# A change to a kernel

A Trainium2 kernel in raw Bass. Each change is traced through the code before it is run; then its result is given, and at the end why.

## The inputs

From the reference program:

~~~python
kernel_name = 'mk_vit_tower_d1_tok_img768_r4_e442e7'
~~~

The reference program's inputs, by name, type and shape:

~~~text
x: float32 [64, 3, 224, 224]
L0_tok_W: float32 [192, 768]
L0_tok_b: float32 [192]
L0_attn_qkv_w: float32 [576, 192]
L0_attn_qkv_b: float32 [576]
L0_attn_ln_g: float32 [192]
L0_attn_ln_b: float32 [192]
L0_ffn_W1: float32 [8, 768, 192]
L0_ffn_b1: float32 [8, 768]
L0_ffn_W2: float32 [8, 192, 768]
L0_ffn_b2: float32 [8, 192]
L0_ffn_Wr1: float32 [192, 192]
L0_ffn_br1: float32 [192]
L0_ffn_Wr2: float32 [8, 192]
L0_ffn_br2: float32 [8]
~~~

## The kernel

This version passes the check below. Parts that the changes do not touch are left out, as marked.

~~~python
from contextlib import ExitStack
import concourse.bass as bass
from concourse import mybir
F32 = mybir.dt.float32
F16 = mybir.dt.float16
BF16 = mybir.dt.bfloat16
U32 = mybir.dt.uint32
I32 = mybir.dt.int32
U16 = mybir.dt.uint16
ALU = mybir.AluOpType
ACT = mybir.ActivationFunctionType
AX = mybir.AxisListType
P = 128
IMAGES = 64
TOKENS = 196
DIM = 192
HI = DIM - P
# ... lines 18 to 20 left out
HEAD_DIM = 16
# ... lines 22 to 39 left out
W_SCALE = 2.0 ** 10
# ... lines 41 to 46 left out
EXPERTS = 8
HIDDEN = 768
FCH = HIDDEN // P
# ... lines 50 to 54 left out
TJ = T // P
# ... lines 56 to 59 left out
TAIL = 8
ROW = XROW + 16
PART = HIDDEN // 2
# ... lines 63 to 69 stand in the diff
MID = 4
MID_PS = 3
RING = 8
SELECT = EXPERTS
# ... lines 74 to 78 left out
HOT = 3
GATE_BLOCKS = 3
def wait(eng, sem, value):
    if not isinstance(value, int) or value > 0:
        eng.wait_ge(sem, value)
# ... lines 84 to 94 left out
        self.before = body + (k // STEPS) // 2
# ... lines 96 to 101 left out
        self.before = body + k // 2
class Router:
    def __init__(self, nc, ctx):
        def sb(name, shape, dt=F32):
            return ctx.enter_context(nc.sbuf_tensor(name, shape, dt))
# ... lines 107 to 114 left out
        self.before = sb("before", [P, P], BF16)
# ... lines 116 to 129 left out
def attention_phase(nc, x_t, w_tok, w_qk_a, w_qk_b, w_v_a, w_v_b, b_tok, b_qk, b_v, ln_cols, row_consts, ident_in,
# ... lines 131 to 133 left out
    with ctx:
        def sb(name, shape, dt=F32):
            return ctx.enter_context(nc.sbuf_tensor(name, shape, dt))
        def ps(name, shape, dt=F32):
            return ctx.enter_context(nc.psum_tensor(name, shape, dt))
        def sem(name):
            return ctx.enter_context(nc.semaphore(name))
# ... lines 141 to 198 left out
        blank = sb("blank", [P, ROW], U16)
# ... lines 200 to 205 left out
        rstd_n = sb("rstd_n", [HALF, TILES])
        shift_n = sb("shift_n", [HALF, TILES])
        xn_n = sb("xn_n", [HALF, TILES, DIM])
# ... lines 209 to 222 stand in the diff
        m_bank = ps("m_bank", [P, 512])
        p_bank = [ps(f"p_bank{i}", [P, 512]) for i in range(2)]
        back_tr = m_bank[0:HALF, 0:2 * P].rearrange("p (u h d) -> p u h d", u=2, h=HG)
        max_tr = m_bank[:, 2 * P:512].bitcast(F16).rearrange("p (u n) -> p u n", u=2)
        W1_PACK = pack[:, 0:W1_COLS].bitcast(F16).rearrange("p (b f) -> p b f", b=5)
# ... lines 228 to 230 left out
        consts_set = sem("consts_set")
# ... lines 232 to 291 left out
        w_hi_ready = sem("w_hi_ready")
# ... lines 293 to 296 left out
        bias_zeroed = sem("bias_zeroed")
        bias_stored = sem("bias_stored")
        SMALL = [(wr1_stage[0][:], wr1_a), (wr1_stage[1][0:HI], wr1_b), (wr1_stage[1][HI:P], wr1_a[0:HI]),
                 (wr1_stage[2][0:HI], wr1_a[HI:P]), (wr1_stage[2][HI:P], wr1_b), (router.br1[:], br1),
# ... lines 301 to 307 stand in the diff
            for hh in range(HG):
                at = which * HI + hh * HEAD_DIM
                LOADS.append((bqk[at:at + HEAD_DIM], b_qk[hh * ROWS:hh * ROWS + HEAD_DIM]))
# ... lines 311 to 321 left out
        SCALES = 4
        CONSTS = SCALES + 12 + 3 + 12
        block = ctx.enter_context(nc.Block())
        @block.sync
        def _(sp):
# ... lines 327 to 332 left out
            def store_parts(pr, low):
                if pr.there:
                    sp.wait_ge((plain_hi_ready, plain_lo_ready)[low], pr.u + 1)
                    sp.wait_ge((tilde_hi_ready, tilde_lo_ready)[low], pr.u + 1)
                    sp.dma_start(stack_parts[low], (qk_hi, qk_lo)[low][:].rearrange("p r b n -> p (r b n)")
                                 ).then_inc(parts_stored[low], 16)
            def stack(pr, low, g):
                if pr.there:
                    sp.wait_ge(parts_stored[low], 16 * (pr.u + 1))
# ... lines 342 to 346 left out
            def rows(dram, pr):
                return dram[bass.ds(pr.u, 1)].rearrange("o c p e -> p (o c) e")
            def store_h(pr):
                if pr.there:
                    sp.wait_ge(h_ready, 2 * pr.u + 2)
                    sp.dma_start(rows(total_rows, pr), h_buf[:]).then_inc(h_stored, 16)
            def load_h(pr):
                if pr.there:
                    sp.wait_ge(h_stored, 16 * (pr.u + 1))
                    sp.dma_start(h_in[:], rows(total_rows, pr)).then_inc(h_loaded, 16)
            def store_y(pr):
                if pr.there:
                    sp.wait_ge(y_ready, pr.u + 1)
                    sp.dma_start(rows(total_rows, pr), att[pr.q][:]).then_inc(y_stored[pr.q], 16)
            def store_rows(pr):
                if pr.there:
                    sp.wait_ge(row_lo_ready, pr.u + 1)
                    sp.dma_start(rows(split_rows, pr), row[pr.q][:]).then_inc(row_stored[pr.q], 16)
            def load_part(body, which):
# ... lines 366 to 369 left out
                for dst, src in (((stage[0][:], part(w1_a, 0, P)), (stage[1][0:HI], part(w1_b, 0, HI)),
                                  (stage[1][HI:P], part(w1_a, 0, HI))),
                                 ((stage[2][0:HI], part(w1_a, HI, P)), (stage[2][HI:P], part(w1_b, HI, P)),
                                  (stage_2[:], w2.rearrange("p e (t c) n -> p (e t) (c n)", t=2)[:, bass.ds(body, 1)]
                                   .rearrange("p o n -> p (o n)"))))[which]:
                    sp.dma_start(dst, src).then_inc(stage_in, 16)
            def store_part(body):
                sp.wait_ge(part_ready, 3 * body + 3)
                out = packed[bass.ds(body, 1)].rearrange("o p n -> (o p) n")
                sp.dma_start(out[:, 0:4 * PART], pack[:, 0:4 * PART]).then_inc(pack_stored, 16)
                sp.dma_start(out[0:HI, 4 * PART:W1_COLS], pack[0:HI, 4 * PART:W1_COLS]).then_inc(pack_stored, 16)
                sp.dma_start(out[:, W1_COLS:PACK - BIAS_COLS], pack[:, W1_COLS:]).then_inc(pack_stored, 16)
            def load_small(half):
                few = len(SMALL) // 2
                for dst, src in (SMALL[:few], SMALL[few:])[half]:
                    sp.dma_start(dst, src).then_inc(small_in, 16)
                if half:
                    sp.dma_start(b1_rows[:], b1).then_inc(bias_in, 16)
                    sp.dma_start(b2_rows[:], b2[0:EXPERTS]).then_inc(bias_in, 16)
            def blank_memory(n):
                if n == 0:
                    sp.wait_ge(setup_n, 1)
                if n < EXPERTS:
# ... lines 393 to 415 stand in the diff
                    sp.dma_start(wtok[:], w_tok).then_inc(wtok_in, 16)
                    load_x(Pair(0, 0, 0))
# ... lines 418 to 422 left out
                    for low in range(2):
                        store_parts(Pair(0, 0, 0), low)
                    for g in range(GROUPS):
                        for low in range(2):
                            stack(Pair(0, 0, 0), low, g)
# ... lines 428 to 474 left out
        def _(pe):
# ... lines 476 to 502 left out
            def transpose_xn(pr, n):
                if pr.there:
# ... lines 505 to 507 left out
                    for c in range(TILES):
                        last = nc.tensor.transpose(bank[:, c * HALF:(c + 1) * HALF], xn[:, c, n, :],
# ... lines 510 to 524 left out
            def project_v(pr, im, tiles):
# ... lines 526 to 532 left out
                if pr.there:
                    for c in tiles:
# ... lines 535 to 541 left out
                        last = nc.tensor.matmul(out, x_b[:, tokens], wv_bl[:], start=False, stop=True)
                    if c == 1:
                        last.then_inc(p_ready[im], 1)
            def transpose_back(st):
                if st.there:
# ... lines 547 to 549 left out
                    for u in range(2):
                        last = nc.tensor.transpose(m_bank[0:HALF, u * P:(u + 1) * P],
# ... lines 552 to 556 left out
            def scores(st, heads):
                if st.there:
# ... lines 559 to 561 left out
                    for hh in heads:
                        head = HG * st.group + hh
                        wait(pe, max_ready, HG * st.s + hh - 1)
                        for u in range(2):
                            last = nc.tensor.matmul(s_bank[hh % 2][0:HALF, u, 0:TOKENS],
# ... lines 567 to 570 left out
            def scores_less_max(st, heads):
                if st.there:
                    if heads[0] == 0:
                        pe.wait_ge(max_rows_ready, st.s + 1)
                    for hh in heads:
                        head = HG * st.group + hh
                        wait(pe, probs_ready, HG * st.s + hh - 1)
                        for v in range(2):
                            out = t_bank[hh % 2][0:HALF, v, 0:TOKENS]
                            last = nc.tensor.matmul(out, k_stack[st.q][:, head, head_cols(st, v)],
                                                    q_stack[st.q][:, head, head_cols(st)], start=True, stop=True)
                        last.then_inc(t_ready, 1)
            def mix(st):
                if st.there:
# ... lines 585 to 588 left out
                    for v in range(2):
                        for hh in range(HG):
                            last = nc.tensor.matmul(o_bank[32 * hh:32 * hh + 32, 0:TOKENS],
# ... lines 592 to 594 left out
            def transpose_max(st):
                if st.there:
                    pe.wait_ge(max_parts_ready, st.s + 1)
                    wait(pe, att_ready, st.s - 2)
                    for u in range(2):
                        last = nc.tensor.transpose(max_tr[:, u, 0:HALF], max_parts[st.odd][:, u, :],
# ... lines 601 to 664 left out
        def _(dve):
# ... lines 666 to 684 left out
            for i in range(2):
                nc.vector.memset(v_buf[i][:, :, :, HEAD_DIM:HEAD_DIM + 1], 1.0).then_inc(consts_set, 1)
            dve.wait_ge(weights_in, 16 * len(LOADS))
            nc.vector.tensor_scalar(bqk_scaled[0:HI], bqk[0:HI, 0:GROUPS], plain_scale[0:HI, 0:1], None, ALU.mult
                                    ).then_inc(consts_set, 1)
            nc.vector.tensor_copy(bqk_scaled[HI:P], bqk[HI:P, GROUPS:2 * GROUPS]).then_inc(consts_set, 1)
            nc.vector.tensor_copy(ident16[:], ident[:]).then_inc(consts_set, 1)
# ... lines 692 to 695 left out
            for whole, high in ((wqk_a, wqk_ah), (wqk_b, wqk_bh)):
                for which in range(2):
                    nc.vector.tensor_copy(blocks(high[:])[:, which], single(whole[:])[:, which]).then_inc(consts_set, 1)
            nc.vector.tensor_copy(wv_ah[:], wv_a[:]).then_inc(consts_set, 1)
            nc.vector.tensor_copy(wv_bh[:], wv_b[:]).then_inc(consts_set, 1)
            dve.wait_ge(consts_set, CONSTS - 6)
            for whole, high, low, n in ((wqk_a, wqk_ah, wqk_al, P), (wqk_b, wqk_bh, wqk_bl, HI)):
                for which in range(2):
                    nc.vector.tensor_tensor(blocks(low[0:n])[:, which], single(whole[0:n])[:, which],
                                            blocks(high[0:n])[:, which], ALU.subtract).then_inc(consts_set, 1)
            nc.vector.tensor_tensor(wv_al[:], wv_a[:], wv_ah[:], ALU.subtract).then_inc(consts_set, 1)
            nc.vector.tensor_tensor(wv_bl[0:HI], wv_b[0:HI], wv_bh[0:HI], ALU.subtract).then_inc(consts_set, 1)
            def set_up_rows():
                nc.vector.memset(blank[:], 0).then_inc(setup_n, 1)
# ... lines 710 to 712 left out
            def prepare_router():
                nc.vector.memset(router.wr1[:], 0.0).then_inc(wr1_split, 1)
                nc.vector.memset(router.wr2[1][HI:P], 0.0).then_inc(wr1_split, 1)
                dve.wait_ge(small_in, 16 * len(SMALL))
                dve.wait_ge(wr1_split, 2)
                for i in range(3):
                    nc.vector.tensor_scalar(router.wr1[:, i, 0:DIM], wr1_stage[i][:], W_SCALE, None, ALU.mult
# ... lines 720 to 723 left out
                nc.vector.scalar_tensor_tensor(router.wr1[:, 3, 0:DIM], wr1_stage[0][:], W_SCALE,
                                               router.wr1[:, 0, 0:DIM], ALU.mult, ALU.subtract).then_inc(wr1_split, 1)
                nc.vector.scalar_tensor_tensor(router.wr1[0:HI, 4, 0:DIM], wr1_stage[1][0:HI], W_SCALE,
                                               router.wr1[0:HI, 1, 0:DIM], ALU.mult, ALU.subtract
                                               ).then_inc(wr1_split, 1)
                nc.vector.tensor_copy(router.carry[:], router.first_slot[:]).then_inc(wr1_split, 1)
            def split_biases():
                def op(ins, n):
# ... lines 732 to 746 stand in the diff
                                               ALU.subtract).then_inc(part_ready, 1)
                nc.vector.scalar_tensor_tensor(W1_PACK[0:HI, 4], stage[1][0:HI], W_SCALE, W1_PACK[0:HI, 1], ALU.mult,
                                               ALU.subtract).then_inc(part_ready, 1)
# ... lines 750 to 788 left out
            def take_h(pr, half):
                if pr.there:
                    dve.wait_ge(p_ready[half], patch_uses(pr.u, half))
# ... lines 792 to 911 left out
        def _(act):
            def high_patches(pr, tile):
                if pr.there:
# ... lines 915 to 918 left out
                    cols = slice(tile * HALF, (tile + 1) * HALF)
# ... lines 920 to 951 left out
            def copy_max_rows(st):
                if st.there:
# ... lines 954 to 956 left out
                    cols = slice(st.image * TOKENS, (st.image + 1) * TOKENS)
# ... lines 958 to 966 left out
            def split_high(pr):
                if pr.there:
# ... lines 969 to 971 left out
                    nc.scalar.copy(x_b[:], xt_b[:]).then_inc(x_high, 1)
# ... lines 973 to 983 left out
            def take_high_plain(pr):
                if pr.there:
# ... lines 986 to 989 left out
                    nc.scalar.copy(qk_hi[:, 0], padded[:, :, 1:TOKENS + 1]).then_inc(plain_hi_ready, 1)
# ... lines 991 to 1006 left out
            def high_rows(pr):
                if pr.there:
                    act.wait_ge(xn_n_ready, TILES * (pr.u + 1))
                    wait(act, row_stored[pr.q], 16 * pr.before)
                    nc.scalar.copy(row[pr.q][:, :, 0:DIM], xn_n[:]).then_inc(row_hi_ready, 1)
            def high_part(body, which):
                if which == 0:
                    act.wait_ge(stage_in, 16 * 6 * body + 16 * 6)
                    wait(act, pack_stored, 16 * 3 * body)
                    for i in range(3):
# ... lines 1017 to 1023 stand in the diff
                    take_xt_b(pr)
                    split_high(pr)
# ... lines 1026 to 1064 left out
        def _(pool):
# ... lines 1066 to 1076 left out
            def layernorm(pr):
                if pr.there:
                    pool.wait_ge(h_ready, 2 * (pr.u + 1))
                    nc.gpsimd.tensor_tensor(centred[:], h_buf[:], meanvar[:, :, 0:1].to_broadcast([HALF, TILES, DIM]),
                                            ALU.subtract).then_inc(centred_ready, 1)
# ... lines 1082 to 1088 left out
            def split_patches(pr, tiles):
                if pr.there:
                    for tile in tiles:
                        cols = slice(tile * HALF, (tile + 1) * HALF)
                        pool.wait_ge(x_hi_ready, TILES * pr.u + tile + 1)
                        nc.gpsimd.tensor_tensor(x_lo[:, :, cols], x_buf[pr.q][:, :, cols], x_hi[:, :, cols],
                                                ALU.subtract).then_inc(x_lo_ready[tile // 2], 1)
# ... lines 1096 to 1101 left out
            def sum_rows(pr):
                if pr.there:
                    pool.wait_ge(att_ready, (pr.u + 1) * STEPS)
                    pool.wait_ge(h_loaded, 16 * (pr.u + 1))
                    nc.gpsimd.tensor_tensor(att[pr.q][:], att[pr.q][:], h_in[:], ALU.add).then_inc(y_ready, 1)
            def inverse_deviation_n(pr):
                if pr.there:
                    pool.wait_ge(meanvar_n_ready, TILES * (pr.u + 1))
                    nc.gpsimd.tensor_tensor(var_n[:], meanvar_n[:, :, 1], eps_n[:], ALU.add).then_inc(var_n_ready, 1)
# ... lines 1111 to 1117 left out
            def low_rows(pr):
                if pr.there:
                    pool.wait_ge(row_hi_ready, pr.u + 1)
                    wait(pool, row_stored[pr.q], 16 * pr.before)
                    nc.gpsimd.tensor_tensor(row[pr.q][:, :, DIM:XROW], xn_n[:], row[pr.q][:, :, 0:DIM], ALU.subtract
# ... lines 1123 to 1129 stand in the diff
                if kk == -FILL:
                    first, second = Pair(0, 0, 0), Pair(0, 0, 1)
                    split_patches(first, (0, 1, 2, 3))
                    split_patches(second, (0, 1))
                    pool.wait_ge(consts_set, CONSTS)
# ... lines 1135 to 1168 left out
def expert_phase(nc, packed, slots, total_rows, split_rows, router):
    ctx = ExitStack()
    with ctx:
        def sb(name, shape, dt=F32):
            return ctx.enter_context(nc.sbuf_tensor(name, shape, dt))
        def ps(name, shape, dt=F32):
# ... lines 1175 to 1181 stand in the diff
        rh = [sb(f"rh{i}", [P, 2, GT]) for i in range(2)]
        score = sb("score", [P, GTILES, EXPERTS])
        top = sb("top", [P, GTILES, 8])
# ... lines 1185 to 1246 left out
        above = sb("above", [P, REST, TJ])
        below = sb("below", [P, REST, TJ])
        valid = sb("valid", [P, REST, TJ])
# ... lines 1250 to 1256 stand in the diff
        gate_m = sb("gate_m", [P, TJ])
        gate_sum = sb("gate_sum", [P, TJ])
        gate = [sb(f"gate{i}", [P, TJ]) for i in range(2)]
        kept = sb("kept", [P, TJ], I32)
        dest = [sb(f"dest{i}", [P, TJ], I32) for i in range(2)]
# ... lines 1262 to 1267 stand in the diff
        r_bank = ps("r_bank", [P, 2, GT])
        small_bank = ps("small_bank", [P, 512])
# ... lines 1270 to 1272 left out
        consts_set = sem("consts_set2")
# ... lines 1274 to 1290 left out
        w_in = [sem(f"w_in{i}") for i in range(DEEP)]
        xT_in = [sem(f"xT_in{i}") for i in range(DEEP)]
        tail_in = [sem(f"tail_in{i}") for i in range(DEEP)]
# ... lines 1294 to 1296 left out
        mh_ready = sem("mh_ready")
        ml_ready = sem("ml_ready")
# ... lines 1299 to 1309 stand in the diff
        PICK = 10
        TILES_KNOWN = 25
# ... lines 1312 to 1320 left out
        def tile_there(i):
            return 0 <= i < NT
        block = ctx.enter_context(nc.Block())
        @block.sync
        def _(sp):
# ... lines 1326 to 1331 left out
            def load_tile(i):
                q = i % DEEP
# ... lines 1334 to 1336 left out
                    sp.wait_ge(plan, TILES_KNOWN)
                e = sp.value_load(expert_i[0:1, i:i + 1], min_val=0, max_val=EXPERTS - 1)
# ... lines 1339 to 1344 stand in the diff
                    for g in range(SELECT - 1):
                        sp.wait_ge(sent[g], SENT)
                last = i + SELECT - 1
                if last < FGROUPS:
                    sp.wait_ge(sent[last % RING], SENT * (last // RING + 1))
                sp.dma_start_transpose(xT[q][:].bitcast(U16), slots[bass.ds(at, T), 0:XROW]).then_inc(xT_in[q], 16)
                wait(sp, gate_step, gate_steps(i - DEEP + 1))
                wait(sp, added, 16 * TJ * (i - DEEP + 1))
                sp.dma_start(tail[q][:], slots[bass.ds(at, T), XROW:XROW + TAIL].rearrange("(j p) c -> p j c", p=P)
# ... lines 1354 to 1356 left out
            for it in range(ITERATIONS):
                load_rows(it + AHEAD)
                if tile_there(it - SELECT):
                    load_tile(it - SELECT)
            sp.wait_ge(added, 16 * TJ * NT)
        @block.tensor
        def _(pe):
            def transpose_rows(g):
                if group_there(g):
                    pe.wait_ge(rows_in[g % RING], 16 * (g // RING + 1))
                    wait(pe, xt_ready, g)
                    for b in range(3):
                        for j in range(GTILES):
                            last = nc.tensor.transpose(x_bank[:, b, j * P:(j + 1) * P],
                                                       row[g % RING][:, j, b * P:(b + 1) * P], router.ident16[:])
                    last.then_inc(xt_ps_ready, 1)
            def router_hidden(g):
                if group_there(g):
                    pe.wait_ge(xt_ready, g + 1)
                    wait(pe, rh_ready, 2 * g)
                    for n in range(2):
                        for b, x in enumerate((0, 1, 2, 0, 1)):
                            last = nc.tensor.matmul(r_bank[:, n, :], router.wr1[:, b, n * P:(n + 1) * P],
                                                    xt[g % 2][:, x, :], start=(b == 0), stop=(b == 4))
                    last.then_inc(r1_ready, 1)
            def router_scores(g):
                if group_there(g):
# ... lines 1384 to 1386 left out
                    for j in range(GTILES):
                        cols = slice(j * P, (j + 1) * P)
                        nc.tensor.matmul(score_ps[:, j, :], rh[g % 2][:, 0, cols], router.wr2[0][:], start=True,
                                         stop=False)
                        last = nc.tensor.matmul(score_ps[:, j, :], rh[g % 2][:, 1, cols], router.wr2[1][:], start=False,
                                                stop=True)
                    last.then_inc(score_ps_ready, 1)
# ... lines 1394 to 1404 left out
            def list_others(e):
                if 0 <= e < EXPERTS:
                    pe.wait_ge(placed, PLACE * FGROUPS)
                    pe.wait_ge(hot_ready, e + 1)
                    for b in range(SPARE_TILES):
                        last = nc.tensor.matmul(spare_ps[:, e, :], hot[e % HOT][:, b, :], listed[:, b, e, :],
                                                start=(b == 0), stop=(b == SPARE_TILES - 1))
                    last.then_inc(spares_ready, 1)
            def hidden(n):
                i, c = n // FCH, n % FCH
                q = i % DEEP
                if c == 0:
                    pe.wait_ge(w_in[q], 16 * (i // DEEP + 1))
                    pe.wait_ge(xT_in[q], 16 * (i // DEEP + 1))
                wait(pe, ml_ready, n - MID_PS + 1)
                o = mid_bank[n % MID_PS][:]
                def w(b, k=P):
                    at = b * PART + (c % PCHUNKS) * P
                    return wst[q][0:k, c // PCHUNKS, at:at + P].bitcast(F16)
# ... lines 1424 to 1429 left out
                nc.tensor.matmul(o, w(4, HI + 3), xe[q][:], start=False, stop=True).then_inc(mid_ready, 1)
            def project(n):
# ... lines 1432 to 1455 stand in the diff
                router_hidden(it)
                count(it - 1)
# ... lines 1458 to 1460 left out
            pe.wait_ge(consts_set, CONSTS)
            for it in range(COMPUTE, ITERATIONS + 1):
                for c in range(FCH):
                    n = FCH * (it - COMPUTE) + c
                    if 0 <= n < FCH * NT:
# ... lines 1466 to 1474 left out
                    list_others(FCH * (it - FULL - SELECT) + c - LAG)
                    if 0 <= n - LAG < FCH * NT:
                        project(n - LAG)
        @block.vector
# ... lines 1479 to 1492 stand in the diff
                    dve.wait_ge(score_ps_ready, g + 1)
                    nc.vector.tensor_tensor(score[:], score_ps, router.br2[:], ALU.add).then_inc(routed, 1)
# ... lines 1495 to 1499 left out
                    nc.vector.tensor_tensor(gap[q][:], top[:, :, 1], top[:, :, 0], ALU.subtract).then_inc(routed, 1)
# ... lines 1501 to 1509 left out
                    nc.vector.tensor_tensor(onehot[q][:], ids[:].unsqueeze(1).unsqueeze(1).to_broadcast(shape),
                                            top_id[:].unsqueeze(3).to_broadcast(shape), ALU.is_equal).then_inc(routed, 1)
# ... lines 1512 to 1712 left out
            def take_low_mid(n):
                dve.wait_ge(mh_ready, n + 1)
                wait(dve, used, n - MID + 1)
                nc.vector.scalar_tensor_tensor(ml[n % MID][:], mid_bank[n % MID_PS][:], 0.0, mh[n % MID][:],
                                               ALU.max, ALU.subtract).then_inc(ml_ready, 1)
            def tile_gates(i):
                q = i % 2
                words = tail[i % DEEP][:].rearrange("p j c -> p (j c)").bitcast(F32).rearrange("p (j c) -> p j c", j=TJ)
                token = tail[i % DEEP][:].rearrange("p j c -> p (j c)").bitcast(I32).rearrange("p (j c) -> p j c", j=TJ)
                base = gate_steps(i)
                dve.wait_ge(tail_in[i % DEEP], 16 * (i // DEEP + 1))
# ... lines 1724 to 1727 left out
                if i >= FULL:
# ... lines 1729 to 1731 left out
                    wait(dve, added, 16 * TJ * (i - 1))
                    nc.vector.tensor_tensor(dest[q][:], kept[:], instead[:, i - FULL, :], ALU.bitwise_or
                                            ).then_inc(gate_step, 1)
                    nc.vector.tensor_tensor(gate_sum[:], gate_m[:], words[:, :, 3], ALU.add).then_inc(gate_step, 1)
                    dve.wait_ge(gate_step, base + 4)
                    nc.vector.tensor_tensor(gate[q][:], gate_sum[:], valid[:, i - FULL, :], ALU.mult
                                            ).then_inc(gate_step, 1)
                else:
                    dve.wait_ge(gate_step, base + 1)
# ... lines 1741 to 1752 stand in the diff
                    if tile_there(i):
                        take_low_mid(FCH * i + c)
                    if c == 0:
                        gates(it - 1)
                    elif c == 1:
                        if tile_there(i - 1):
                            evict(i - 1)
# ... lines 1760 to 1764 left out
                    elif c == 4:
                        if tile_there(i):
# ... lines 1767 to 1777 left out
        def _(act):
            def take_xt(g):
                if group_there(g):
                    act.wait_ge(xt_ps_ready, g + 1)
                    wait(act, r1_ready, g - 1)
                    nc.scalar.copy(xt[g % 2][:], x_bank).then_inc(xt_ready, 1)
            def router_relu(g):
                if group_there(g):
                    act.wait_ge(r1_ready, g + 1)
                    wait(act, score_ps_ready, g - 1)
                    for n in range(2):
                        nc.scalar.activation(rh[g % 2][:, n, :], r_bank[:, n, :], ACT.Relu, bias=router.br1[:, n:n + 1],
                                             scale=1.0 / W_SCALE).then_inc(rh_ready, 1)
# ... lines 1791 to 1796 left out
            def copy_edge(i):
                if tile_there(i):
                    q = i % DEEP
                    act.wait_ge(xT_in[q], 16 * (i // DEEP + 1))
                    wait(act, used, FCH * (i - DEEP + 1))
                    nc.scalar.copy(xe[q][0:HI, :], xT[q][0:HI, 1, :]).then_inc(xe_ready, 1)
            def take_high_mid(n):
# ... lines 1804 to 1817 stand in the diff
                router_relu(it)
                if it + 1 < COMPUTE:
                    take_xt(it + 1)
            act.wait_ge(consts_set, CONSTS)
            copy_edge(0)
            for it in range(COMPUTE, ITERATIONS + 1):
                i = it - COMPUTE
                for c in range(FCH):
                    if tile_there(i):
                        take_high_mid(FCH * i + c)
# ... lines 1828 to 1840 stand in the diff
                           allow_small_or_imprecise_dtypes=True).then_inc(masks_set, 1)
            nc.gpsimd.iota(row_no[:], [[P, TJ]], base=0, channel_multiplier=1,
# ... lines 1843 to 1854 left out
            def send(g):
                if group_there(g):
# ... lines 1857 to 1859 left out
                    for j in range(GTILES):
                        for k in range(2):
                            nc.gpsimd.indirect_dma_start(
                                out=slots,
                                out_offset=bass.IndirectOffsetOnAxis(ap=spot[g % RING][:, j, k:k + 1], axis=0),
                                in_=row[g % RING][:, j, :].bitcast(U16), in_offset=None).then_inc(sent[g % RING], 16)
            def add_rows(i):
                if tile_there(i):
                    q = i % 2
                    token = tail[i % DEEP][:].rearrange("p j c -> p (j c)").bitcast(U32).rearrange(
                        "p (j c) -> p j c", j=TJ)
                    pool.wait_ge(evicted, TJ * (i + 1))
                    pool.wait_ge(gate_step, gate_steps(i + 1))
                    wait(pool, added, 16 * TJ * i)
                    for j in range(TJ):
                        to = token[:, j, 0:1] if i < FULL else dest[q][:, j:j + 1].bitcast(U32)
                        nc.gpsimd.indirect_dma_start(
                            out=total_rows, out_offset=bass.IndirectOffsetOnAxis(ap=to, axis=0),
                            in_=y_out[q][:, j, :], in_offset=None, compute_op=ALU.add).then_inc(added, 16)
            for it in range(ITERATIONS + 1):
                number_tokens(it)
                add_rows(it - COMPUTE - 1)
# ... lines 1882 to 1888 stand in the diff
    def by_pair(rows):
        return rows.rearrange("(u c p) e -> u c p e", c=TILES, p=HALF)
    with ExitStack() as ctx:
        router = Router(nc, ctx)
        attention_phase(nc, x_t, w_tok, w_qk_a, w_qk_b, w_v_a, w_v_b, b_tok, b_qk, b_v, ln_cols, row_consts, ident,
                        w1_a, w1_b, w2, b1, wr1_a, wr1_b, br1, wr2_a, wr2_b, br2, b2, expert_ids, packed, slots,
                        stack_parts, by_pair(out), by_pair(split), router)
        expert_phase(nc, packed, slots, out, split.rearrange("(g t) e -> g t e", t=GT), router)
def layout(x, L0_tok_W, L0_tok_b, L0_attn_qkv_w, L0_attn_qkv_b, L0_attn_ln_g, L0_attn_ln_b, L0_ffn_W1, L0_ffn_b1,
# ... lines 1898 to 1908 left out
    row_consts = np.zeros((P, 2 + HG), np.float32)
# ... lines 1910 to 1951 left out
~~~

## The check

Each version is built for the chip and then run in the instruction-level simulator with its race detector on. The run must end, and the outputs must be finite and agree with the reference within bounds. A version can fail by a data race, a semaphore race, a deadlock, NaN or inf, wrong values, a read of memory that it has not written, or a refusal by the build. The simulator fills memory that was never written with NaN and refuses most reads of bytes that still belong to an earlier tile. The race detector takes semaphore waits and drains, with what follows from them, as order. Queue order serves between TensorE's matmuls and transposes, except in the row-tile case below; on another engine it does not order a compute instruction's write after an earlier compute instruction's read, whatever the distance. It also counts as data races, when nothing orders them, two engines on one PSUM bank and 32-partition quadrant, reads included; two matmuls from different row tiles of one tiling mode into one bank and quadrant; and two Pool instructions in which different Q7 cores both read or both write the same 16 partitions, the cores being counted from each operand's start partition. A wait on an engine's compute instruction covers its earlier compute instructions. Most reads of SBUF or PSUM bytes last written under another tensor's name are refused, padding included.

## Change 1, to the kernel above

~~~diff
--- before.py
+++ after.py
@@ -63,7 +63,7 @@
 PCHUNKS = FCH // 2
 W1_COLS = 5 * PART
 W2_COLS = PCHUNKS * DIM
-BIAS_COLS = DIM // 2
+BIAS_COLS = DIM
 PACK = W1_COLS + 2 * W2_COLS + BIAS_COLS
 LAG = 2
 DEEP = 3
@@ -209,14 +209,14 @@
         row = [sb(f"row{i}", [HALF, TILES, XROW], F16) for i in range(2)]
         stage = [sb(f"stage{i}", [P, PART]) for i in range(3)]
         stage_2 = sb("stage_2", [P, W2_COLS])
-        pack = sb("pack", [P, PACK - BIAS_COLS], BF16)
+        pack = sb("pack", [P, PACK - BIAS_COLS], U16)
+        w2_pack = pack[:, W1_COLS:].bitcast(BF16)
         wr1_stage = [sb(f"wr1_stage{i}", [P, DIM]) for i in range(3)]
         b1_rows = sb("b1_rows", [EXPERTS * FCH, P])
         b1_rest = [sb(f"b1_rest{i}", [EXPERTS * FCH, P]) for i in range(3)]
         b1_split = sb("b1_split", [EXPERTS * FCH, 3, P], F16)
         b2_rows = sb("b2_rows", [EXPERTS, DIM])
-        b2_rest = [sb(f"b2_rest{i}", [EXPERTS, DIM]) for i in range(3)]
-        b2_split = sb("b2_split", [EXPERTS, 3, DIM], BF16)
+        b2_scaled = sb("b2_scaled", [EXPERTS, DIM])
         s_bank = [ps(f"s_bank{i}", [P, 2, 256]) for i in range(2)]
         t_bank = [ps(f"t_bank{i}", [P, 2, 256]) for i in range(2)]
         o_bank = ps("o_bank", [P, 512])
@@ -301,7 +301,7 @@
                  (router.wr2[0][:], wr2_a), (router.wr2[1][0:HI], wr2_b), (router.br2[:], br2),
                  (router.ids[:], expert_ids)]
         WR1_OPS = 9
-        BIAS_OPS = 12
+        BIAS_OPS = 7
         LOADS = [(wqk_a[:], w_qk_a), (wqk_b[:], w_qk_b), (wv_a[:], w_v_a), (wv_b[:], w_v_b), (btok[:], b_tok),
                  (bv[:], b_v), (lnc[:], ln_cols), (rowc[:], row_consts), (ident[:], ident_in)]
         for which in range(2):
@@ -393,23 +393,21 @@
                     sp.dma_start(slots[n * CAP:n * CAP + T].rearrange("(p j) c -> p j c", p=P),
                                  blank[:].unsqueeze(1).to_broadcast([P, TJ, ROW])).then_inc(blanked, 16)
                 elif n == EXPERTS:
-                    zeros = blank[:, 0:BIAS_COLS].bitcast(BF16).unsqueeze(1).to_broadcast([P, 2 * EXPERTS, BIAS_COLS])
-                    sp.dma_start(packed[:, :, PACK - BIAS_COLS:].rearrange("h p n -> p h n"), zeros
-                                 ).then_inc(bias_zeroed, 16)
-                elif n == EXPERTS + 1:
-                    zeros = blank[HI:P, 0:PART].bitcast(BF16).unsqueeze(1).to_broadcast([P - HI, 2 * EXPERTS, PART])
+                    zeros = blank[HI:P, 0:PART].unsqueeze(1).to_broadcast([P - HI, 2 * EXPERTS, PART])
                     sp.dma_start(packed[:, HI:P, 4 * PART:W1_COLS].rearrange("h p n -> p h n"), zeros
                                  ).then_inc(bias_zeroed, 16)
             def store_biases():
                 sp.wait_ge(bias_split, BIAS_OPS)
-                sp.wait_ge(bias_zeroed, 32)
+                sp.wait_ge(bias_zeroed, 16)
                 for h in range(2 * EXPERTS):
                     sp.dma_start(packed[h, HI:HI + 3, 4 * PART:W1_COLS].bitcast(F16)
                                  .rearrange("r (c f) -> c r f", c=PCHUNKS),
                                  b1_split[PCHUNKS * h:PCHUNKS * (h + 1)]).then_inc(bias_stored, 16)
                 for t in range(2):
-                    sp.dma_start(packed.rearrange("(e t) p n -> e t p n", t=2)[:, t, 0:3, PACK - BIAS_COLS:],
-                                 b2_split[:, :, t * BIAS_COLS:(t + 1) * BIAS_COLS]).then_inc(bias_stored, 16)
+                    half = DIM // 2
+                    sp.dma_start(packed.rearrange("(e t) p n -> e t p n", t=2)[:, t, :, PACK - BIAS_COLS:].bitcast(F32),
+                                 b2_scaled[:, t * half:(t + 1) * half].unsqueeze(1).to_broadcast([EXPERTS, P, half])
+                                 ).then_inc(bias_stored, 16)
             def step(body, kk):
                 k = kk % STEPS
                 if kk == -FILL:
@@ -732,15 +730,13 @@
                     ins.then_inc(bias_split, 1)
                     dve.wait_ge(bias_split, n)
                 dve.wait_ge(bias_in, 32)
-                n = 0
-                for rows, rest, split in ((b1_rows, b1_rest, b1_split), (b2_rows, b2_rest, b2_split)):
-                    op(nc.vector.tensor_scalar(rest[0][:], rows[:], W_SCALE, None, ALU.mult), n + 1)
-                    op(nc.vector.tensor_copy(split[:, 0], rest[0][:]), n + 2)
-                    op(nc.vector.tensor_tensor(rest[1][:], rest[0][:], split[:, 0], ALU.subtract), n + 3)
-                    op(nc.vector.tensor_copy(split[:, 1], rest[1][:]), n + 4)
-                    op(nc.vector.tensor_tensor(rest[2][:], rest[1][:], split[:, 1], ALU.subtract), n + 5)
-                    op(nc.vector.tensor_copy(split[:, 2], rest[2][:]), n + 6)
-                    n += 6
+                op(nc.vector.tensor_scalar(b1_rest[0][:], b1_rows[:], W_SCALE, None, ALU.mult), 1)
+                op(nc.vector.tensor_copy(b1_split[:, 0], b1_rest[0][:]), 2)
+                op(nc.vector.tensor_tensor(b1_rest[1][:], b1_rest[0][:], b1_split[:, 0], ALU.subtract), 3)
+                op(nc.vector.tensor_copy(b1_split[:, 1], b1_rest[1][:]), 4)
+                op(nc.vector.tensor_tensor(b1_rest[2][:], b1_rest[1][:], b1_split[:, 1], ALU.subtract), 5)
+                op(nc.vector.tensor_copy(b1_split[:, 2], b1_rest[2][:]), 6)
+                op(nc.vector.tensor_scalar(b2_scaled[:], b2_rows[:], W_SCALE, None, ALU.mult), 7)
             def low_part(body):
                 dve.wait_ge(w_hi_ready, 4 * body + 3)
                 nc.vector.scalar_tensor_tensor(W1_PACK[:, 3], stage[0][:], W_SCALE, W1_PACK[:, 0], ALU.mult,
@@ -1017,7 +1013,7 @@
                         nc.scalar.activation(W1_PACK[:, i], stage[i][:], ACT.Identity, scale=W_SCALE
                                              ).then_inc(w_hi_ready, 1)
                 else:
-                    nc.scalar.copy(pack[:, W1_COLS:W1_COLS + W2_COLS], stage_2[:]).then_inc(w_hi_ready, 1)
+                    nc.scalar.copy(w2_pack[:, 0:W2_COLS], stage_2[:]).then_inc(w_hi_ready, 1)
             def fill_pipeline():
                 for u in range(2):
                     pr = Pair(0, 0, u)
@@ -1123,7 +1119,7 @@
                                             ).then_inc(row_lo_ready, 1)
             def low_part(body):
                 pool.wait_ge(w_hi_ready, 4 * body + 4)
-                nc.gpsimd.tensor_tensor(pack[:, W1_COLS + W2_COLS:], stage_2[:], pack[:, W1_COLS:W1_COLS + W2_COLS],
+                nc.gpsimd.tensor_tensor(w2_pack[:, W2_COLS:], stage_2[:], w2_pack[:, 0:W2_COLS],
                                         ALU.subtract).then_inc(part_ready, 1)
             def step(body, kk):
                 k = kk % STEPS
@@ -1175,7 +1171,6 @@
             return ctx.enter_context(nc.psum_tensor(name, shape, dt))
         def sem(name):
             return ctx.enter_context(nc.semaphore(name))
-        three = sb("three", [P, P], BF16)
         ids, first_slot, carry = router.ids, router.first_slot, router.carry
         row = [sb(f"row_r{i}", [P, GTILES, ROW], F16) for i in range(RING)]
         xt = [sb(f"xt2{i}", [P, 3, GT], F16) for i in range(2)]
@@ -1250,7 +1245,7 @@
         keep = sb("keep", [P, REST, TJ], I32)
         unused = sb("unused", [P, REST, TJ])
         instead = sb("instead", [P, REST, TJ], I32)
-        wst = [sb(f"wst{i}", [P, 2, PACK], BF16) for i in range(DEEP)]
+        wst = [sb(f"wst{i}", [P, 2, PACK], U16) for i in range(DEEP)]
         xT = [sb(f"xT{i}", [P, 3, T], F16) for i in range(DEEP)]
         xe = [sb(f"xe{i}", [HI + 3, T], F16) for i in range(DEEP)]
         tail = [sb(f"tail{i}", [P, TJ, TAIL], U16) for i in range(DEEP)]
@@ -1262,6 +1257,7 @@
         mh = [sb(f"mh{i}", [P, T], BF16) for i in range(MID)]
         ml = [sb(f"ml{i}", [P, T], BF16) for i in range(MID)]
         y_out = [sb(f"y_out{i}", [P, TJ, DIM]) for i in range(2)]
+        gated_b2 = sb("gated_b2", [P, TJ, DIM])
         mid_bank = [ps(f"mid_bank{i}", [P, 512]) for i in range(MID_PS)]
         y_bank = [ps(f"y_bank{i}", [P, 2, 256]) for i in range(2)]
         x_bank = ps("x_bank", [P, 512]).bitcast(F16)[:, 0:3 * GT].rearrange("p (b n) -> p b n", b=3)
@@ -1299,11 +1295,13 @@
         used = sem("used")
         evicted = sem("evicted")
         added = sem("added")
+        bias_gated = sem("bias_gated")
+        y_half = sem("y_half")
         number_ready = sem("number_ready")
         listed_ready = sem("listed_ready")
         hot_ready = sem("hot_ready")
         spares_ready = sem("spares_ready")
-        CONSTS = 5
+        CONSTS = DEEP
         ROUTE = 10
         GATES = 4
         PLACE = 5
@@ -1339,6 +1337,7 @@
                 at = sp.value_load(base_i[0:1, i:i + 1], min_val=0, max_val=EXPERTS * CAP - T)
                 wait(sp, used, FCH * (i - DEEP + 1))
                 wait(sp, xe_ready, i - DEEP + 1)
+                wait(sp, bias_gated, TJ * (i - DEEP + 1))
                 sp.dma_start(wst[q][:], packed.rearrange("(e t) p n -> e t p n", t=2)[bass.ds(e, 1)]
                              .rearrange("o t p n -> p (o t) n")).then_inc(w_in[q], 16)
                 if i == 0:
@@ -1432,24 +1431,21 @@
                 i, c = n // FCH, n % FCH
                 q = i % DEEP
                 pe.wait_ge(ml_ready, n + 1)
-                if c == 0:
-                    wait(pe, evicted, TJ * i)
                 at = W1_COLS + (c % PCHUNKS) * DIM
-                high = wst[q][:, c // PCHUNKS, at:at + DIM]
-                low = wst[q][:, c // PCHUNKS, W2_COLS + at:W2_COLS + at + DIM]
+                high = wst[q][:, c // PCHUNKS, at:at + DIM].bitcast(BF16)
+                low = wst[q][:, c // PCHUNKS, W2_COLS + at:W2_COLS + at + DIM].bitcast(BF16)
                 for j in range(TJ):
                     cols = slice(j * P, (j + 1) * P)
                     o = y_bank[j // 2][:, j % 2, 0:DIM]
+                    if c == 0 and j % 2 == 0:
+                        wait(pe, evicted, TJ * (i - 1) + j + 2)
                     nc.tensor.matmul(o, mh[n % MID][:, cols], high, start=(c == 0 and j % 2 == 0), stop=False,
                                      skip_group_check=True)
                     nc.tensor.matmul(o, mh[n % MID][:, cols], low, start=False, stop=False, skip_group_check=True)
-                    last = nc.tensor.matmul(o, ml[n % MID][:, cols], high, start=False, stop=False,
+                    last = nc.tensor.matmul(o, ml[n % MID][:, cols], high, start=False, stop=(c == FCH - 1),
                                             skip_group_check=True)
-                if c == FCH - 1:
-                    for j in range(TJ):
-                        last = nc.tensor.matmul(y_bank[j // 2][:, j % 2, 0:DIM], three[:],
-                                                wst[q][:, :, PACK - BIAS_COLS:], start=False, stop=True,
-                                                skip_group_check=True)
+                    if c == FCH - 1 and j == 1:
+                        last.then_inc(y_half, 1)
                 last.then_inc(used, 1)
             transpose_rows(0)
             for it in range(COMPUTE):
@@ -1479,14 +1475,11 @@
         def _(dve):
             for s in range(RING):
                 nc.vector.memset(row[s][:, :, XROW:ROW], 0.0).then_inc(rows_set, 1)
-            nc.vector.memset(three[:], 0.0).then_inc(consts_set, 1)
             for i in range(DEEP):
                 nc.vector.memset(xe[i][HI:HI + 3, :], 1.0).then_inc(consts_set, 1)
             for s in range(4):
                 nc.vector.memset(scan[s][:, 0:4], 0.0)
             nc.vector.tensor_copy(taken[:], first_slot[:])
-            dve.wait_ge(consts_set, 4)
-            nc.vector.memset(three[0:3, :], 1.0).then_inc(consts_set, 1)
             def route(g):
                 if group_there(g):
                     q = g % 2
@@ -1741,12 +1734,17 @@
                     nc.vector.tensor_tensor(gate[q][:], gate_m[:], words[:, :, 3], ALU.add).then_inc(gate_step, 1)
             def evict(i):
                 q = i % 2
-                dve.wait_ge(used, FCH * (i + 1))
+                dve.wait_ge(bias_gated, TJ * (i + 1))
                 dve.wait_ge(gate_step, gate_steps(i + 1))
                 wait(dve, added, 16 * TJ * (i - 1))
-                for j in (2, 3):
-                    nc.vector.tensor_scalar(y_out[q][:, j, :], y_bank[j // 2][:, j % 2, 0:DIM], gate[q][:, j:j + 1],
-                                            None, ALU.mult).then_inc(evicted, 1)
+                for j in range(TJ):
+                    if j == 0:
+                        dve.wait_ge(y_half, i + 1)
+                    elif j == 2:
+                        dve.wait_ge(used, FCH * (i + 1))
+                    nc.vector.scalar_tensor_tensor(y_out[q][:, j, :], y_bank[j // 2][:, j % 2, 0:DIM],
+                                                   gate[q][:, j:j + 1], gated_b2[:, j, :], ALU.mult, ALU.add
+                                                   ).then_inc(evicted, 1)
             for it in range(ITERATIONS + 1):
                 i = it - COMPUTE
                 for c in range(FCH):
@@ -1804,14 +1802,14 @@
                 act.wait_ge(mid_ready, n + 1)
                 wait(act, used, n - MID + 1)
                 nc.scalar.activation(mh[n % MID][:], mid_bank[n % MID_PS][:], ACT.Relu).then_inc(mh_ready, 1)
-            def evict(i):
+            def gate_bias(i):
                 q = i % 2
-                act.wait_ge(used, FCH * (i + 1))
                 act.wait_ge(gate_step, gate_steps(i + 1))
-                wait(act, added, 16 * TJ * (i - 1))
-                for j in (0, 1):
-                    nc.scalar.mul(y_out[q][:, j, :], y_bank[j // 2][:, j % 2, 0:DIM], gate[q][:, j:j + 1]
-                                  ).then_inc(evicted, 1)
+                wait(act, evicted, TJ * i)
+                b2_row = wst[i % DEEP][:, :, PACK - BIAS_COLS:].bitcast(F32)
+                for j in range(TJ):
+                    nc.scalar.mul(gated_b2[:, j, :].rearrange("p (t n) -> p t n", t=2), b2_row, gate[q][:, j:j + 1]
+                                  ).then_inc(bias_gated, 1)
             take_xt(0)
             for it in range(COMPUTE):
                 gap_exponentials(it - 1)
@@ -1828,13 +1826,12 @@
                     if c == 0:
                         gap_exponentials(it - 1)
                         take_xt(it)
-                    elif c == 1:
-                        if tile_there(i - 1):
-                            evict(i - 1)
                     elif c == 2:
                         router_relu(it)
                     elif c == 5:
                         copy_edge(i + 1)
+                        if tile_there(i):
+                            gate_bias(i)
         @block.gpsimd
         def _(pool):
             nc.gpsimd.iota(tile_no[:], [[1, REST]], base=0, channel_multiplier=0,
@@ -1882,7 +1879,7 @@
                 send(it - 1)
 def build(nc, x_t, w_tok, w_qk_a, w_qk_b, w_v_a, w_v_b, b_tok, b_qk, b_v, ln_cols, row_consts, ident, w1_a, w1_b, w2, b1,
           wr1_a, wr1_b, br1, wr2_a, wr2_b, br2, b2, expert_ids, out):
-    packed = nc.dram_tensor("packed", (2 * EXPERTS, P, PACK), BF16).ap()
+    packed = nc.dram_tensor("packed", (2 * EXPERTS, P, PACK), U16).ap()
     slots = nc.dram_tensor("slots", (EXPERTS * CAP, ROW), U16).ap()
     stack_parts = nc.dram_tensor("stack_parts", (2, P, 2 * BLOCKS * COLS), F16).ap()
     split = nc.dram_tensor("split_rows", (ROWS_ALL, XROW), F16).ap()
~~~

### Trace

1. Hunks in order.
   - `BIAS_COLS` goes from 96 to 192. `PACK` becomes 1920 + 2·576 + 192 = 3264, and `PACK - BIAS_COLS` stays 3072.
   - `pack` becomes U16 with a BF16 view `w2_pack`. `b2_rest` and `b2_split` give way to `b2_scaled`, and `BIAS_OPS` goes from 12 to 7.
   - `blank_memory` drops one zeroing DMA. `store_biases` waits for 16 and stores b2 as fp32, broadcast over 128 rows.
   - `split_biases` is unrolled to 7 ops. The ACT and Pool weight parts use `w2_pack`.
   - `three` is removed. `wst` and `packed` become U16, `gated_b2` and semaphores `bias_gated` and `y_half` are added, and `CONSTS` becomes 3.
   - `load_tile` gains a wait on `bias_gated`.
   - `project` splits its `evicted` wait by bank, drops the bias matmuls and increments `y_half`.
   - The two `three` memsets and the DVE wait between them go.
   - DVE `evict` takes all four j, adding `gated_b2`. ACT `evict` becomes `gate_bias`, moved to c == 5.

2. Bias preparation. Each `op` increments `bias_split` and then waits for its own n, 1 to 7, with one increment per op, so 7 matches `BIAS_OPS`. The chain rest[0], split 0, rest[1], split 1, rest[2], split 2 is ordered at each link. `b2_rows` is covered by `dve.wait_ge(bias_in, 32)`, and both loads that feed it remain.

3. Zeroing. Could `bias_zeroed` fall short of 16, or `blank_memory(EXPERTS + 1)` misbehave? The branch at n == EXPERTS gives exactly one DMA, 16. A call with n = 9 matches no branch and does nothing. The source `blank[HI:P, 0:PART]` is 384 of 400 columns, U16 to U16. The removed zeros covered columns 3072 on; the new b2 store must fill all of them.

4. b2 store. The destination for each t is [8 experts, 128 rows, 192 U16], seen as fp32 [8, 128, 96]; the source is 8 partitions, step 0 × 128, 96 fp32. Together t = 0 and 1 fill columns 3072–3263 of every row of all 16 blocks, so no byte is left unwritten. The destination names each element once; a DMA source may repeat, as the Trainium skill's DMA page says. There are 16 + 2 DMAs on `bias_stored`, as before. Columns do not overlap with `store_part`, which ends at 3072. The b1 rows overlap only the zeroed area, and `sp.wait_ge(bias_zeroed, 16)` orders that.

5. Dtypes. `pack`, `packed` and `wst` are all U16, so those DMAs need no cast. W1 reads use `.bitcast(F16)` and the W2 operands use `.bitcast(BF16)`, matching `mh` and `ml`. The fp32 view starts at byte 6144 and the block stride is 6528 bytes; both are multiples of 4. Whether the builder's `bitcast` accepts a widening on a sliced 3-D view is not shown. The printed widening views of `tail` are flattened first, which leaves a small doubt but no evidence of a refusal.

6. Arithmetic. Before, y = gate·(sum + W_SCALE·b2). Now y = gate·sum + gate·(W_SCALE·b2). `b2_row` is [P, 2, 96], with t = 0 holding columns 0–95 and t = 1 columns 96–191; `gated_b2` viewed as `p (t n)` puts them in the same order. The values agree.

7. Constants. `consts_set` now gets three increments from the `xe` memsets, and `CONSTS = DEEP = 3`. The removed `dve.wait_ge(consts_set, 4)` guarded `three`. It did not cover the `scan` memsets or the `taken` copy, which came after the increments it counted, so nothing depends on it for them.

8. Does `gate_bias` read `wst` before its load lands? It has no wait on `w_in`. In the same ACT trip `take_high_mid(FCH*i + 5)` ran first with `act.wait_ge(mid_ready, n + 1)`, which needs `hidden(6i+5)`. PE issued that after `pe.wait_ge(w_in[q], ...)` at c == 0. The order follows from that chain.

9. Reuse of `wst`. For i = 3, `load_tile` waits `bias_gated` ≥ 4, which is `gate_bias(0)`; for i = 5, ≥ 12, which is tiles 0–2. With `used` this covers both readers of the slot.

10. `gated_b2` has one buffer. `gate_bias(i)` waits `evicted` ≥ 4i, so `evict(i-1)` has read it. `evict(i)` waits `bias_gated` ≥ 4(i+1). For i = 0 the first wait is skipped and nothing was there to read.

11. `gate[q]`, two buffers: `tile_gates(i)` overwrites what `gate_bias(i-2)` and `evict(i-2)` read. The exact DVE trip of `tile_gates` is left out; the printed frame has a `tile_there(i)` block at c == 4. Taken there, `evict(i-1)` at c == 1 precedes it and waits `bias_gated` ≥ 4i, covering ACT. It also waits `used` ≥ 6i; project(6(i-1)) had waited `evicted` up to 4(i-1), which covers DVE's `evict(i-2)`.

12. PSUM. Bank y0 holds j = 0, 1 and y1 holds j = 2, 3. `y_half` rises on the last matmul of j == 1 at c == 5, after which PE touches y1 only, so DVE's first two reads are on another bank. Tile i+1 at c == 0 waits `evicted` ≥ 4i+2 before y0 and 4i+4 before y1. DVE alone now increments `evicted`, in j order, so those counts name the right evictions. For i = 0 the values are -2 and 0, both skipped. The start flags are unchanged, and each j is closed by `stop=(c == FCH - 1)`.

13. New operands. `scalar_tensor_tensor` takes one PSUM input, one SBUF input and a pointer scalar, all starting at partition 0. That respects the skill's PSUM page, which allows a VectorE instruction at most one PSUM tensor input. The ACT mul with a per-partition scale stays within SBUF.

14. Deadlock? Middle trip: DVE at c == 1 does `take_low_mid(6i+1)`, then `evict(i-1)`. That needs project(6i-1), which PE issues after hidden(6i+1), already satisfied. It also needs `gate_bias(i-1)`, placed at the end of ACT's previous trip behind `copy_edge(i)`. DVE's `take_low_mid(6i)` already depends on later ACT work than that. `gate_bias(i-1)` needs `evict(i-2)` and `tile_gates(i-1)`, both from DVE's earlier trip. PE's project(6i) comes after. Last tile: `gate_bias(NT-1)` runs in its own trip and `evict(NT-1)` one trip later, as before. No cycle appears.

15. Output buffers. `evict` keeps `wait(dve, added, 16 * TJ * (i - 1))`, and `add_rows` waits `evicted` ≥ 4(i+1), so all four writes precede the scatter.

16. Space. The expert phase grows by 3·384 + 3072 - 256 = 3968 bytes per partition; the attention phase shrinks. The full total cannot be formed from the printed lines.

17. Weighing: every suspicion closed. The riskiest new access is ACT's read of `wst`, closed by the `mid_ready` wait in `take_high_mid`. The remaining doubt is the widening bitcasts and unseen lines. The forecast is a pass.

Verdict before the run: it passes the check (chance of passing: 80 in 100).

### Result

The version passed the check. It also gave the right result on a Trainium2 chip.

## Why change 1 passed

A near version produced NaN or inf:

~~~text
NonfiniteError: packed has 256 nan elements, 0.030637254901960783%
~~~

From that version to this one (the hunks that bear on the fault; 7 others are left out):

~~~diff
--- before.py
+++ after.py
@@ -1245,5 +1246,5 @@
         unused = sb("unused", [P, REST, TJ])
         instead = sb("instead", [P, REST, TJ], I32)
-        wst = [sb(f"wst{i}", [P, 2, PACK], BF16) for i in range(DEEP)]
+        wst = [sb(f"wst{i}", [P, 2, PACK], U16) for i in range(DEEP)]
         xT = [sb(f"xT{i}", [P, 3, T], F16) for i in range(DEEP)]
         xe = [sb(f"xe{i}", [HI + 3, T], F16) for i in range(DEEP)]
@@ -1432,6 +1433,6 @@
                 pe.wait_ge(ml_ready, n + 1)
                 at = W1_COLS + (c % PCHUNKS) * DIM
-                high = wst[q][:, c // PCHUNKS, at:at + DIM]
-                low = wst[q][:, c // PCHUNKS, W2_COLS + at:W2_COLS + at + DIM]
+                high = wst[q][:, c // PCHUNKS, at:at + DIM].bitcast(BF16)
+                low = wst[q][:, c // PCHUNKS, W2_COLS + at:W2_COLS + at + DIM].bitcast(BF16)
                 for j in range(TJ):
                     cols = slice(j * P, (j + 1) * P)
@@ -1880,5 +1880,5 @@
 def build(nc, x_t, w_tok, w_qk_a, w_qk_b, w_v_a, w_v_b, b_tok, b_qk, b_v, ln_cols, row_consts, ident, w1_a, w1_b, w2, b1,
           wr1_a, wr1_b, br1, wr2_a, wr2_b, br2, b2, expert_ids, out):
-    packed = nc.dram_tensor("packed", (2 * EXPERTS, P, PACK), BF16).ap()
+    packed = nc.dram_tensor("packed", (2 * EXPERTS, P, PACK), U16).ap()
     slots = nc.dram_tensor("slots", (EXPERTS * CAP, ROW), U16).ap()
     stack_parts = nc.dram_tensor("stack_parts", (2, P, 2 * BLOCKS * COLS), F16).ap()
~~~

Between the scaling into `b2_scaled` and the read in `gate_bias`, the new b2 path only moves bits. The place it could most easily have broken is the element type under which those bits travel. `store_biases` writes fp32 `b2_scaled` through `.bitcast(F32)` into the last 192 columns, so each value occupies two 16-bit elements. The low half is mantissa bits and can have any pattern; read as bf16, some patterns are NaN.

The near version declared `packed` and `wst` BF16. Its message counts 256 NaN at 0.0306%, which is 256 of 835,584 = 2·128·3264: the size of the one-expert load into `wst`, likely where the check fired. 256 is 2 elements repeated over the 128 broadcast rows, as two unlucky low halves would give.

This version declares `packed` and `wst` U16, which has no NaN, and views only the W2 columns with `.bitcast(BF16)` in `project`; `gate_bias` views the bias columns as F32. The finiteness check comes from the message; the bit layout comes from the code. No cast appears in these moves, so the near version's bits would probably have stayed right on a chip (not run).

The trace in hindsight. The outcome was right, but the deciding reason was missed. Step 5 noted that all three buffers are U16 and "need no cast", without asking why BF16 would fail: fp32 low halves can read as bf16 NaN. Steps 4, 8 and 12 soundly close the b2 fill, the `wst` read and the bank split; their counts hold. Step 17 is false: "every suspicion closed", since step 5 left the widening bitcast open. The result settles that doubt: the build accepts it. Step 11 rested on the left-out trip of `tile_gates`, and step 16 could not form the space total; the pass agrees with both.

To carry over. When fp32 bits are packed into a buffer shared with 16-bit weights, check the type under which the whole buffer is moved: moved as BF16, the halves can count as NaN; an integer type with views at the readers, as here, avoids that.
